# A change to a kernel

A Trainium2 kernel in raw Bass. Each change is traced through the code before it is run; then its result is given, and at the end why.

## The inputs

From the reference program:

~~~python
kernel_name = 'mk_cond_seq_d1_seqx_r2_49be34'
~~~

The reference program's inputs, by name, type and shape:

~~~text
x: float32 [2, 2048, 512]
cond_1024: float32 [2, 512]
L0_cond_norm_g: float32 [512]
L0_cond_norm_b: float32 [512]
L0_cond_Wq: float32 [512, 512]
L0_cond_bq: float32 [512]
L0_cond_Wk: float32 [512, 512]
L0_cond_bk: float32 [512]
L0_cond_Wv: float32 [512, 512]
L0_cond_bv: float32 [512]
L0_cond_emb_W: float32 [512, 1024]
L0_cond_emb_b: float32 [1024]
L0_cond_sn_g: float32 [512]
L0_cond_sn_b: float32 [512]
L0_cond_out_W: float32 [512, 512]
L0_cond_out_b: float32 [512]
~~~

## The kernel

This version passes the check below. Parts that the changes do not touch are left out, as marked.

~~~python
import math
from contextlib import ExitStack
import concourse.bass as bass
from concourse import mybir
F32 = mybir.dt.float32
F16 = mybir.dt.float16
I32 = mybir.dt.int32
ALU = mybir.AluOpType
ACT = mybir.ActivationFunctionType
AX = mybir.AxisListType
P = 128
HEADS = 16
EPS = 1e-5
Z_SCALE = 256.0
EK_SHIFT = 15 * math.log(2.0)
TOP = 8192.0
EXPONENT = 0x7F800000
GUESS = 0x5F3759DF - (1 << 22) - (1 << 31)
X_STEPS = 16
Y_STEPS = 9
LOWEST = -3.4028234e38
def linear_attention_block(nc, x, cond, norm_g, norm_b, Wq, bq, Wk, bk, Wv, bv, emb_W, emb_b,
                           sn_g, sn_b, out_W, out_b, out):
    B, T, D = x.shape
    C = D // P
    DH = D // HEADS
    HC = P // DH
    NP = T // (2 * P)
    YW = HC * (DH + 1)
    NR = (2 + B) * C
    x_v = x.rearrange("b (i p u) c -> (b i) p u c", p=P, u=2)
    out_v = out.rearrange("b (i p u) c -> (b i) p u c", p=P, u=2)
    def chunked(w):
        return w.rearrange("(j p) n -> p j n", p=P)
    def rows(v):
        return v.rearrange("(j p) -> j p", p=P)
    with ExitStack() as ctx:
        def sb(name, shape, dt=F32):
            return ctx.enter_context(nc.sbuf_tensor(name, shape, dt))
        def sem(name):
            return ctx.enter_context(nc.semaphore(name))
# ... lines 42 to 45 left out
        NB = 3 + 4 * B
        wide = sb("wide", [P, NB, D])
        kb_row, qb_row, vb_row = wide[:, 0, :], wide[:, 1, :], wide[:, 2, :]
        def batch_row(kind, b):
            return wide[:, 3 + 4 * b + kind, :]
        MUL, ADD, GOB, GATE = range(4)
        ident = sb("ident", [P, P])
        ident16 = sb("ident16", [P, P], F16)
        ones = sb("ones", [P, P])
        z256 = sb("z256", [P, 1])
        cols = sb("cols", [P, NR])
        prm = sb("prm", [NR, P])
        silu2 = sb("silu2", [P, B * C])
        silu_t = sb("silu_t", [P, B * C])
        size_c = sb("size_c", [P, C])
        stat = sb("stat", [P, 3])
        stat_m = sb("stat_m", [1, 1])
        norm_top = sb("norm_top", [P, 2, C])
        pow2 = sb("pow2", [P, 3 + B])
        top_r = sb("top_r", [P, 3 + B])
        bound = sb("bound", [B, 2])
        bound_d = sb("bound_d", [B, B])
        inv_k, inv_q = sb("inv_k", [P, 1]), sb("inv_q", [P, 1])
        inv_o = sb("inv_o", [P, B])
        zh = sb("zh", [P, 2 * NP, D], F16)
        zl = sb("zl", [P, 2 * NP, D], F16)
        zT = sb("zT", [P, 2 * NP, 2, C, P], F16)
        k_all = sb("k_all", [P, NP, 2, D])
        x_in = sb("x_in", [P, 4, 2, D])
        z_sb = sb("z_sb", [P, 2, 2, D])
        bn6 = sb("bn6", [P, 2, 6])
        mv = sb("mv", [P, 2, 2])
        half_v = sb("half_v", [P, 2])
        root = sb("root", [P, 2, 2])
        root_t = sb("root_t", [P, 2])
        z_nmr = sb("z_nmr", [P, 2, 2])
        acc = sb("acc", [P, 2, D])
        m_col = sb("m_col", [P, C])
        m_diag = sb("m_diag", [P, C, P])
        m_row = m_diag[:, :, :].rearrange("p j c -> p (j c)")
        ek = sb("ek", [P, 2, 2, D])
        ekh, ekl = (x_in[:, n, :, :].rearrange("p u c -> p (u c)").bitcast(F16)
                    .rearrange("p (a u c) -> p a u c", a=2, u=2) for n in (2, 3))
        r_s = sb("r_s", [P, C])
        ctx_bd = sb("ctx_bd", [P, C, HC, DH + 1])
        q_sb = sb("q_sb", [P, 2, 2, D])
        q_max = sb("q_max", [P, 2, 2, HEADS])
        eqT = sb("eqT", [P, 2, C, P])
        r_q = sb("r_q", [P, 2, HEADS])
        y_bn6 = sb("y_bn6", [P, 2, 6])
        y_mv = sb("y_mv", [P, 2, 2])
        y_half_v = sb("y_half_v", [P, 2])
        y_root = sb("y_root", [P, 2, 2])
        y_root_t = sb("y_root_t", [P, 2])
        spot = sb("spot", [P, 2, 1])
        y_nmr = sb("y_nmr", [P, 2, 2])
        gT = ek[:, :, :, :].rearrange("p a u c -> p (a u) c")
        y_sb = ek
        spare = k_all[:, :, :, :].rearrange("p i u c -> p (i u c)")
        PAIR = 2 * D
        t_sb = spare[:, 0:PAIR].rearrange("p (u c) -> p u c", u=2)
        sT = spare[:, PAIR:2 * PAIR].bitcast(F16).rearrange("p (s u j c) -> p s u j c", s=2, u=2, j=C)
        fo = spare[:, 2 * PAIR:4 * PAIR].rearrange("p (a u c) -> p a u c", a=2, u=2)
        xr = spare[:, 4 * PAIR:8 * PAIR].rearrange("p (a u c) -> p a u c", a=4, u=2)
        wk_raw, wo_raw = (spare[:, n * C * D:(n + 1) * C * D].rearrange("p (j n) -> p j n", j=C) for n in range(2))
        wq_raw = wk_raw
        SNG, SNB, OUTB, COND, EMBB, EMB = 3, 4, 5, 6, 7, 9
        emb_front = ek[:, :, :, :].rearrange("p a u c -> p (a u) c").rearrange("p (j h) c -> p j (h c)", h=2)
        emb_back = q_sb[:, :, :, :].rearrange("p a u c -> p (a u) c").rearrange("p (j h) c -> p j (h c)", h=2)
        scratch = nc.dram_tensor("rows_scratch", [B, 4 * D], F32, kind="Internal").ap()
        ps = ctx.enter_context(nc.psum_tensor("ps", [P, 8, D], F32))
        ps16 = ps[:, :, :].bitcast(F16)
        Q_BANK, K_BANK, EQT_BANK, Y_BANK, OUT_BANK, ST_BANK = 0, 2, 2, 4, 6, 7
        G_BANK, M_BANK, CTX_BANK = 2, 6, 6
        names = """prm_in bias_in rows_in x_in_done wk_in wq_in wv_in wo_in emb_in const_ready prm_T cols_ready
            silu_ready silu2_ready emb_done emb_kept scr_out wide_in stat_ready statT stat_max_done
            stat_b bias_done bias_ready wk_hi w_scaled w_high wk_ready w_ready wv_ready row_step bound_diag bound_b
            scales_ready setup_step x_stats x_step stat_ready_z z_ready zh_ready zl_ready t_done zT_ready
            k_done k_ready kmax_done kT_done mdiag_ready mrow_done mrow_ready acc_cleared
            ksub_first exp_tile ekh_first ekl_first ksub_done exp_done ekh_ready ekl_ready s_done g_pair s_sum gT_ready
            ctx_done ctx_step ctx_ready
            q_done q_evac qmax_done qsub_done qexp_done eqT_done eqT_ready y_done y_ready y_stats y_step
            ystat_ready gated n_ready mul_ready h_ready tanh_ready s_ready sT_done sh_ready sl_ready o_done
            fin_ready xr_in xg_ready out_ready stored rq_step last_gated last_ready""".split()
        S = {n: sem(n) for n in names}
        block = ctx.enter_context(nc.Block())
        first_q = [0 if b == 0 else 2 for b in range(B)]
        def starts(g, n):
            return isinstance(g, int) and g < n
        def is_last(g, u):
            return isinstance(g, int) and (g, u) == (B * NP - 1, 1)
        def ahead(i, g, u, n):
            return i + (u + n) // 2, g + (u + n) // 2, (u + n) % 2
        def lives(i):
            return not isinstance(i, int) or 0 <= i < NP
        def over_tiles(eng, b, peel, step):
            first = b * NP
            for u in range(-1, 2 * peel):
                step(u // 2, first + u // 2, u % 2)
            with eng.Fori(peel, NP - 3) as i:
                for u in range(2):
                    step(i, i + first, u)
        def over_pairs(eng, b, peel, end, step):
            first = b * NP
            peeled = peel if b == 0 else 0
            for i in range(peeled):
                step(i, first + i)
            with eng.Fori(peeled, end) as i:
                step(i, i + first)
        @block.sync
        def _(sp):
            sp.dma_start(x_in[:, 0, :, :], x_v[0]).then_inc(S["x_in_done"], 16)
            sp.dma_start(wk_raw, chunked(Wk)).then_inc(S["wk_in"], 16)
            for n in range(1, 4):
                sp.wait_ge(S["x_in_done"], 16 * n)
                sp.dma_start(x_in[:, n, :, :], x_v[n]).then_inc(S["x_in_done"], 16)
            sp.dma_start(emb_front, chunked(emb_W)[:, 0:2, :]).then_inc(S["emb_in"], 16)
            sp.dma_start(emb_back, chunked(emb_W)[:, 2:4, :]).then_inc(S["emb_in"], 16)
            sp.dma_start(wv[:, :, :], chunked(Wv)).then_inc(S["wv_in"], 16)
            def load_x(g):
                sp.wait_ge(S["x_in_done"], 16 * g)
                if not starts(g, 4):
                    sp.wait_ge(S["z_ready"], 2 * g - 6)
                sp.dma_start(x_in[:, g % 4, :, :], x_v[g]).then_inc(S["x_in_done"], 16)
            def load_residual(g):
                if not starts(g, 1):
                    sp.wait_ge(S["xr_in"], 16 * g)
                sp.dma_start(xr[:, g % 4, :, :], x_v[g]).then_inc(S["xr_in"], 16)
            def store(g):
                if not starts(g, 1):
                    sp.wait_ge(S["stored"], 16 * g)
                if is_last(g, 1):
                    sp.wait_ge(S["out_ready"], 2 * g + 1)
                    sp.dma_start(out_v[g][:, 0, :], fo[:, g % 2, 0, :]).then_inc(S["stored"], 16)
                    sp.wait_ge(S["last_ready"], 1)
                    sp.dma_start(out_v[g][:, 1, :], fo[:, g % 2, 1, :]).then_inc(S["stored"], 16)
                else:
                    sp.wait_ge(S["out_ready"], 2 * g + 2)
                    sp.dma_start(out_v[g], fo[:, g % 2, :, :]).then_inc(S["stored"], 16)
            for b in range(B):
                first = b * NP
                for i in range(4 if b == 0 else 6, NP):
                    load_x(first + i)
                if b + 1 < B:
                    load_x(first + NP)
                    load_x(first + NP + 1)
                if b == 0:
                    sp.wait_ge(S["ksub_first"], 1)
                    sp.wait_ge(S["ksub_done"], 2)
                    sp.dma_start(wq_raw, chunked(Wq)).then_inc(S["wq_in"], 16)
                    sp.wait_ge(S["ksub_done"], 4)
                    sp.dma_start(wo_raw, chunked(out_W)).then_inc(S["wo_in"], 16)
                    sp.wait_ge(S["bound_diag"], 1)
                    sp.dma_start(scratch.rearrange("b (r n) -> b r n", n=D),
                                 wide[0:B, SNG:SNG + 4, :]).then_inc(S["scr_out"], 16)
                    sp.wait_ge(S["scr_out"], 16)
                    sp.dma_start(wide[:, 3:NB, :].rearrange("p n c -> p (n c)"),
                                 scratch.rearrange("b r -> (b r)").rearrange("(o r) -> o r", o=1)
                                 .broadcast_to([P, 4 * B * D])).then_inc(S["wide_in"], 16)
                sp.wait_ge(S["ksub_done"], first + NP)
                for i in range(4):
                    load_residual(first + i)
                if b + 1 < B:
                    sp.wait_ge(S["g_pair"], first + NP)
                    load_x(first + NP + 2)
                    load_x(first + NP + 3)
                    load_x(first + NP + 4)
                    load_x(first + NP + 5)
                def step(i, g):
                    store(g)
                    load_residual(g + 4)
                over_pairs(sp, b, 1, NP - 4, step)
                for i in range(NP - 4, NP):
                    store(first + i)
            sp.wait_ge(S["stored"], 16 * B * NP + 16)
        @block.gpsimd
        def _(pool):
            pool.memset(ident[:, :], 0.0).then_inc(S["const_ready"], 1)
            pool.memset(ones[:, :], 1.0).then_inc(S["const_ready"], 1)
            pool.wait_ge(S["const_ready"], 2)
            pool.affine_select(out=ident[:, :], in_=ident[:, :], compare_op=ALU.not_equal, fill=1.0, base=0,
                               pattern=[[-1, P]], channel_multiplier=1).then_inc(S["const_ready"], 1)
            pool.wait_ge(S["const_ready"], 3)
            pool.tensor_copy(ident16[:, :], ident[:, :]).then_inc(S["const_ready"], 1)
            def low_z(g, i):
                pool.wait_ge(S["zh_ready"], g + 1)
                pool.tensor_tensor(zl[:, bass.ts(i, 2), :], z_sb[:, g % 2, :, :], zh[:, bass.ts(i, 2), :],
                                   ALU.subtract).then_inc(S["zl_ready"], 1)
            def modulation_rows():
                def row(n):
                    return wide[0:B, n, :]
                def link(n, out_row, a, c, op):
                    pool.tensor_tensor(out_row, a, c, op).then_inc(S["row_step"], 1)
                    pool.wait_ge(S["row_step"], n)
                pool.wait_ge(S["rows_in"], 80)
                pool.wait_ge(S["emb_kept"], 1)
                link(1, wide[0:B, EMB:EMB + 2, :], wide[0:B, EMB:EMB + 2, :], wide[0:B, EMBB:EMBB + 2, :], ALU.add)
                link(2, row(EMB), row(EMB), ones[0:B, 0:1].broadcast_to([B, D]), ALU.add)
                link(3, row(SNG), row(SNG), row(EMB), ALU.mult)
                link(4, row(SNB), row(SNB), row(EMB), ALU.mult)
                link(5, row(SNB), row(SNB), row(EMB + 1), ALU.add)
                link(6, row(OUTB), row(OUTB), row(COND), ALU.mult)
            def sub_max(g, i):
                if not starts(g, 2):
                    pool.wait_ge(S["s_done"], g - 1)
                    pool.wait_ge(S["ekl_ready"], g - 1)
                pool.tensor_tensor(ek[:, g % 2, :, :], k_all[:, i, :, :],
                                   m_row.rearrange("p (o c) -> p o c", o=1).broadcast_to([P, 2, D]),
                                   ALU.subtract).then_inc(S["ksub_done"], 1)
            def split_low(w, raw, n):
                pool.wait_ge(S["w_high"], n)
                pool.tensor_tensor(w[:, 1, :, :], raw, w[:, 0, :, :], ALU.subtract).then_inc(S["w_ready"], 1)
            def sub_q_max(g, u):
                pool.wait_ge(S["qmax_done"], 2 * g + u + 1)
                q = q_sb[:, g % 2, u, :].rearrange("p (h d) -> p h d", d=DH)
                m = q_max[:, g % 2, u, :].rearrange("p (h o) -> p h o", o=1)
                pool.tensor_tensor(q, q, m.broadcast_to([P, HEADS, DH]), ALU.subtract).then_inc(S["qsub_done"], 1)
            def modulate(g, u, b):
                pool.wait_ge(S["n_ready"], 2 * g + u + 1)
                y = y_sb[:, g % 2, u, :]
                pool.tensor_tensor(y, y, batch_row(MUL, b), ALU.mult).then_inc(S["mul_ready"], 1)
            def residual(g, u, b):
                pool.wait_ge(S["xr_in"], 16 * g + 16)
                r = xr[:, g % 4, u, :]
                pool.tensor_tensor(r, r, batch_row(GOB, b), ALU.add).then_inc(S["xg_ready"], 1)
            def add_residual(g, u, b):
                pool.wait_ge(S["fin_ready"], 2 * g + u + 1)
                pool.tensor_tensor(fo[:, g % 2, u, :], fo[:, g % 2, u, :], batch_row(GATE, b),
                                   ALU.mult).then_inc(S["gated"], 1)
                pool.wait_ge(S["wide_in"], 16)
                pool.wait_ge(S["gated"], 2 * g + u + 1)
                pool.wait_ge(S["xg_ready"], 2 * g + u + 1)
                pool.tensor_tensor(fo[:, g % 2, u, :], fo[:, g % 2, u, :], xr[:, g % 4, u, :],
                                   ALU.add).then_inc(S["out_ready"], 1)
            for b in range(B):
                first = b * NP
                if b == 0:
                    for n in range(3):
                        low_z(n, n)
                    pool.memset(acc[:, :, :], LOWEST).then_inc(S["acc_cleared"], 1)
                with pool.Fori(3, NP) as i:
                    low_z(i + first, i)
                pool.wait_ge(S["kT_done"], b + 1)
                pool.memset(acc[:, :, :], 0.0).then_inc(S["acc_cleared"], 1)
                pool.wait_ge(S["mrow_ready"], b + 1)
                if b > 0:
                    pool.wait_ge(S["ctx_done"], b)
                else:
                    pool.wait_ge(S["emb_done"], 2)
                pool.tensor_tensor(ek[:, first % 2, 1, :], k_all[:, 0, 1, :], m_row,
                                   ALU.subtract).then_inc(S["ksub_done"], 1)
                sub_max(first + 1, 1)
                if b + 1 < B:
                    for i in range(2, NP):
                        sub_max(first + i, i)
                        if i == 3:
                            modulation_rows()
# ... lines 303 to 337 left out
        def _(act):
# ... lines 339 to 351 left out
            def keep_out(g, u, b):
                act.wait_ge(S["o_done"], 2 * g + u + 1)
                if u == 0 and not starts(g, 2):
                    act.wait_ge(S["stored"], 16 * g - 16)
                act.activation(fo[:, g % 2, u, :], ps[:, OUT_BANK, :], ACT.Identity,
                               scale=inv_o[:, b:b + 1]).then_inc(S["fin_ready"], 1)
            def normalise_z(g):
                act.wait_ge(S["stat_ready_z"], g + 1)
                if not starts(g, 2):
                    act.wait_ge(S["zl_ready"], g - 1)
                for u in range(2):
                    act.activation(z_sb[:, g % 2, u, :], x_in[:, g % 4, u, :], ACT.Identity,
                                   bias=z_nmr[:, g % 2, u:u + 1],
                                   scale=root[:, g % 2, u:u + 1]).then_inc(S["z_ready"], 1)
            def high_z(g, i):
                act.wait_ge(S["z_ready"], 2 * g + 2)
                act.activation(zh[:, bass.ts(i, 2), :], z_sb[:, g % 2, :, :], ACT.Copy).then_inc(S["zh_ready"], 1)
            def keep_zT(g, i, u):
                if u == 0:
                    act.wait_ge(S["t_done"], 2 * g + 2)
                act.activation(zT[:, 2 * i + u, :, :, :].rearrange("p s j c -> p (s j c)"), ps16[:, Q_BANK + u, :],
                               ACT.Copy).then_inc(S["zT_ready"], 1)
            def exp_k(g, b):
                act.wait_ge(S["ksub_done"], g + 1)
                e = ek[:, g % 2, :, :]
                act.activation(e, e, ACT.Exp).then_inc(S["exp_done"], 1)
                act.wait_ge(S["exp_done"], g - b)
                if not starts(g, 2):
                    act.wait_ge(S["g_pair"], g - 1)
                act.activation(ekh[:, g % 2, :, :], e, ACT.Copy).then_inc(S["ekh_ready"], 1)
            def exp_q(g, u):
                act.wait_ge(S["qsub_done"], 2 * g + u + 1)
                q = q_sb[:, g % 2, u, :]
                act.activation(q, q, ACT.Exp).then_inc(S["qexp_done"], 1)
            def keep_eqT(g, u):
                act.wait_ge(S["eqT_done"], 2 * g + u + 1)
                if not starts(g, 1):
                    act.wait_ge(S["y_done"], 2 * g + u - 1)
                act.activation(eqT[:, u, :, :].rearrange("p j c -> p (j c)"), ps[:, EQT_BANK + u, :],
                               ACT.Copy).then_inc(S["eqT_ready"], 1)
            def normalise_y(g, u):
                act.wait_ge(S["ystat_ready"], 2 * g + u + 1)
                y = y_sb[:, g % 2, u, :]
                act.activation(y, y, ACT.Identity, bias=y_nmr[:, g % 2, u:u + 1],
                               scale=y_root[:, g % 2, u:u + 1]).then_inc(S["n_ready"], 1)
            def tanh_h(g, u):
                act.wait_ge(S["cols_ready"], 1)
                act.wait_ge(S["h_ready"], 2 * g + u + 1)
                act.activation(t_sb[:, u, :], y_sb[:, g % 2, u, :], ACT.Tanh, scale=0.5).then_inc(S["tanh_ready"], 1)
            def high_s(g, u, b):
                act.wait_ge(S["sT_done"], 2 * g + u + 1)
                if not starts(g, 1):
                    act.wait_ge(S["o_done"], 2 * g + u - 1)
                act.activation(sT[:, 0, u, :, :].rearrange("p j c -> p (j c)"), ps[:, ST_BANK, :], ACT.Identity,
                               scale=top_r[:, 3 + b:4 + b]).then_inc(S["sh_ready"], 1)
# ... lines 407 to 432 left out
                def step_a(i, g):
                    if not (b > 0 and isinstance(i, int)):
                        for u in range(2):
                            keep_zT(g + 1, i + 1, u)
                    normalise_z(g + 3)
                    high_z(g + 3, i + 3)
# ... lines 439 to 531 left out
        def _(dve):
            def newton_square(y, half, tmp):
                return dve.scalar_tensor_tensor(out=tmp, in0=y, scalar=y, in1=half, op0=ALU.mult, op1=ALU.mult)
            def newton_root(y, tmp):
                return dve.scalar_tensor_tensor(out=y, in0=tmp, scalar=-1.5, in1=y, op0=ALU.add, op1=ALU.mult)
            def first_guess(y, half):
                return dve.tensor_scalar(y.bitcast(I32), half.bitcast(I32), -0.5, float(GUESS), ALU.mult, ALU.add)
            def stats_x(g, u):
                dve.wait_ge(S["x_in_done"], 16 * g + 16)
                if not starts(g, 1):
                    dve.wait_ge(S["x_step"], X_STEPS * g - X_STEPS + 2)
                dve.bn_stats(bn6[:, u, :], x_in[:, g % 4, u, :]).then_inc(S["x_stats"], 1)
            def aggregate_x(g):
                if not starts(g, 1):
                    dve.wait_ge(S["stat_ready_z"], g)
                dve.wait_ge(S["x_stats"], 2 * g + 2)
                dve.memset(root_t[:, :], 0.0)
                for u in range(2):
                    dve.bn_aggr(mv[:, u, :], bn6[:, u, :]).then_inc(S["x_step"], 1)
            def halve_x(g):
                dve.wait_ge(S["x_step"], X_STEPS * g + 2)
                dve.tensor_scalar(half_v[:, :], mv[:, :, 1], EPS, 0.5 / Z_SCALE ** 2, ALU.add,
                                  ALU.mult).then_inc(S["x_step"], 1)
            def guess_x(g):
                if not starts(g, 2):
                    dve.wait_ge(S["z_ready"], 2 * g - 2)
                dve.wait_ge(S["x_step"], X_STEPS * g + 3)
                first_guess(root[:, g % 2, :], half_v[:, :]).then_inc(S["x_step"], 1)
            def square_x(g, n):
                dve.wait_ge(S["x_step"], X_STEPS * g + 4 * n + 4)
                for u in range(2):
                    newton_square(root[:, g % 2, u:u + 1], half_v[:, u:u + 1],
                                  root_t[:, u:u + 1]).then_inc(S["x_step"], 1)
            def root_x(g, n):
                dve.wait_ge(S["x_step"], X_STEPS * g + 4 * n + 6)
                for u in range(2):
                    newton_root(root[:, g % 2, u:u + 1], root_t[:, u:u + 1]).then_inc(S["x_step"], 1)
            def finish_x(g):
                dve.wait_ge(S["x_step"], X_STEPS * g + 16)
                dve.scalar_tensor_tensor(out=z_nmr[:, g % 2, :], in0=mv[:, :, 0], scalar=-1.0,
                                         in1=root[:, g % 2, :], op0=ALU.mult,
                                         op1=ALU.mult).then_inc(S["stat_ready_z"], 1)
            def front_start(g):
                for u in range(2):
                    stats_x(g, u)
                aggregate_x(g)
                halve_x(g)
                guess_x(g)
            def front_end(g):
                for n in range(3):
                    square_x(g, n)
                    root_x(g, n)
                finish_x(g)
            def front(g):
                front_start(g)
                front_end(g)
            def keep_k(g, i, u):
                bank = K_BANK + 2 * (g % 2) + u
                dve.wait_ge(S["k_done"], 2 * g + u + 1)
                dve.scalar_tensor_tensor(out=k_all[:, i, u, :], in0=ps[:, bank, :], scalar=inv_k[:, 0:1],
                                         in1=kb_row, op0=ALU.mult, op1=ALU.add).then_inc(S["k_ready"], 1)
            def running_max(g, i, u):
                dve.wait_ge(S["k_ready"], 2 * g + u + 1)
                if not starts(g, 1):
                    dve.wait_ge(S["kmax_done"], 2 * g + u - 1)
                dve.tensor_tensor(acc[:, u, :], acc[:, u, :], k_all[:, i, u, :], ALU.max).then_inc(S["kmax_done"], 1)
            def split_ek(g):
                dve.wait_ge(S["ekh_ready"], g + 1)
                if not starts(g, 2):
                    dve.wait_ge(S["g_pair"], g - 1)
                dve.tensor_tensor(ekl[:, g % 2, :, :], ek[:, g % 2, :, :], ekh[:, g % 2, :, :],
                                  ALU.subtract).then_inc(S["ekl_ready"], 1)
                if not starts(g, 1):
                    dve.wait_ge(S["s_done"], g)
                dve.tensor_tensor(acc[:, :, :], acc[:, :, :], ek[:, g % 2, :, :], ALU.add).then_inc(S["s_done"], 1)
            def keep_q(g, u):
                dve.wait_ge(S["q_done"], 2 * g + u + 1)
                if not starts(g, 2):
                    dve.wait_ge(S["eqT_done"], 2 * g + u - 3)
                dve.scalar_tensor_tensor(out=q_sb[:, g % 2, u, :], in0=ps[:, Q_BANK + u, :], scalar=inv_q[:, 0:1],
                                         in1=qb_row, op0=ALU.mult, op1=ALU.add).then_inc(S["q_evac"], 1)
            def max_q(g, u):
                dve.wait_ge(S["q_evac"], 2 * g + u + 1)
                dve.tensor_reduce(q_max[:, g % 2, u, :], q_sb[:, g % 2, u, :].rearrange("p (h d) -> p h d", d=DH),
                                  AX.X, ALU.max).then_inc(S["qmax_done"], 1)
            both = ps[:, Y_BANK:Y_BANK + 2, 0:2 * YW].rearrange("p a (h d) -> p a h d", d=DH + 1)
            def invert_sum(g, u):
                dve.wait_ge(S["y_done"], 2 * g + u + 1)
                dve.reciprocal(r_q[:, u, :].rearrange("p (a h o) -> p a h o", a=2, o=1),
                               both[:, :, :, DH:DH + 1]).then_inc(S["rq_step"], 1)
            def keep_y(g, u):
                dve.wait_ge(S["rq_step"], 2 * g + u + 1)
                if not starts(g, 2):
                    dve.wait_ge(S["sT_done"], 2 * g + u - 3)
                dve.tensor_tensor(y_sb[:, g % 2, u, :].rearrange("p (a h d) -> p a h d", a=2, d=DH),
                                  both[:, :, :, 0:DH],
                                  r_q[:, u, :].rearrange("p (a h o) -> p a h o", a=2, o=1)
                                  .broadcast_to([P, 2, HEADS // 2, DH]), ALU.mult).then_inc(S["y_ready"], 1)
            def stats_y(g, u):
                dve.wait_ge(S["y_ready"], 2 * g + u + 1)
                dve.memset(spot[:, u, 0:1], 0.0)
                dve.bn_stats(y_bn6[:, u, :], y_sb[:, g % 2, u, :]).then_inc(S["y_stats"], 1)
            def y_at(g, u):
                return g * (2 * Y_STEPS) + u * Y_STEPS
            def aggregate_y(g, u):
                dve.wait_ge(S["y_stats"], 2 * g + u + 1)
                dve.memset(y_root_t[:, u:u + 1], 0.0)
                dve.bn_aggr(y_mv[:, u, :], y_bn6[:, u, :]).then_inc(S["y_step"], 1)
            def halve_y(g, u):
                dve.wait_ge(S["y_step"], y_at(g, u) + 1)
                dve.tensor_scalar(y_half_v[:, u:u + 1], y_mv[:, u, 1:2], EPS, 0.5, ALU.add,
                                  ALU.mult).then_inc(S["y_step"], 1)
            def guess_y(g, u):
                dve.wait_ge(S["y_step"], y_at(g, u) + 2)
                first_guess(y_root[:, g % 2, u:u + 1], y_half_v[:, u:u + 1]).then_inc(S["y_step"], 1)
            def square_y(g, u, n):
                dve.wait_ge(S["y_step"], y_at(g, u) + 2 * n + 3)
                newton_square(y_root[:, g % 2, u:u + 1], y_half_v[:, u:u + 1],
                              y_root_t[:, u:u + 1]).then_inc(S["y_step"], 1)
            def root_y(g, u, n):
                dve.wait_ge(S["y_step"], y_at(g, u) + 2 * n + 4)
                newton_root(y_root[:, g % 2, u:u + 1], y_root_t[:, u:u + 1]).then_inc(S["y_step"], 1)
            def finish_y(g, u):
                dve.wait_ge(S["y_step"], y_at(g, u) + 9)
                dve.scalar_tensor_tensor(out=y_nmr[:, g % 2, u:u + 1], in0=y_mv[:, u, 0:1], scalar=-1.0,
                                         in1=y_root[:, g % 2, u:u + 1], op0=ALU.mult,
                                         op1=ALU.mult).then_inc(S["ystat_ready"], 1)
            def shift_h(g, u, b):
                dve.wait_ge(S["mul_ready"], 2 * g + u + 1)
                y = y_sb[:, g % 2, u, :]
                dve.tensor_tensor(y, y, batch_row(ADD, b), ALU.add).then_inc(S["h_ready"], 1)
            def silu_h(g, u):
                dve.wait_ge(S["tanh_ready"], 2 * g + u + 1)
                y = y_sb[:, g % 2, u, :]
                dve.scalar_tensor_tensor(out=y, in0=t_sb[:, u, :], scalar=1.0, in1=y, op0=ALU.add,
                                         op1=ALU.mult).then_inc(S["s_ready"], 1)
            def low_s(g, u, b):
                dve.wait_ge(S["sh_ready"], 2 * g + u + 1)
                dve.scalar_tensor_tensor(out=sT[:, 1, u, :, :].rearrange("p j c -> p (j c)"), in0=ps[:, ST_BANK, :],
                                         scalar=top_r[:, 3 + b:4 + b],
                                         in1=sT[:, 0, u, :, :].rearrange("p j c -> p (j c)"), op0=ALU.mult,
                                         op1=ALU.subtract).then_inc(S["sl_ready"], 1)
            def finish_out(g, u, b):
                dve.wait_ge(S["o_done"], 2 * g + u + 1)
                dve.wait_ge(S["stored"], 16 * g - 16)
                dve.scalar_tensor_tensor(out=fo[:, g % 2, u, :], in0=ps[:, OUT_BANK, :], scalar=inv_o[:, b:b + 1],
                                         in1=batch_row(GATE, b), op0=ALU.mult,
                                         op1=ALU.mult).then_inc(S["last_gated"], 1)
                dve.wait_ge(S["last_gated"], 1)
                dve.wait_ge(S["xg_ready"], 2 * g + u + 1)
                dve.tensor_tensor(fo[:, g % 2, u, :], fo[:, g % 2, u, :], xr[:, g % 4, u, :],
                                  ALU.add).then_inc(S["last_ready"], 1)
            done = [0]
            def link(ins):
                done[0] += 1
                ins.then_inc(S["setup_step"], 1)
                dve.wait_ge(S["setup_step"], done[0])
            front(0)
            dve.wait_ge(S["prm_T"], 1)
            dve.tensor_copy(cols[:, :], ps[:, 7, 0:NR]).then_inc(S["cols_ready"], 1)
            dve.wait_ge(S["cols_ready"], 1)
            dve.wait_ge(S["silu_ready"], 1)
            dve.scalar_tensor_tensor(out=silu2[:, :], in0=silu_t[:, :], scalar=1.0, in1=cols[:, 2 * C:NR],
                                     op0=ALU.add, op1=ALU.mult).then_inc(S["silu2_ready"], 1)
            def size_weight(n, raw, came, scaled):
                dve.wait_ge(came, 16)
                link(dve.tensor_reduce(size_c[:, :], raw, AX.X, ALU.max, apply_absolute_value=True))
                if scaled:
                    link(dve.tensor_tensor(size_c[:, :], size_c[:, :], cols[:, 0:C], ALU.mult))
                dve.tensor_reduce(stat[:, n:n + 1], size_c[:, :], AX.X, ALU.max,
                                  apply_absolute_value=True).then_inc(S["stat_ready"], 1)
            def size_all(n):
                dve.wait_ge(S["statT"], n + 1)
                dve.tensor_reduce(stat_m[:, :], ps[0:1, 7, 0:P], AX.X, ALU.max).then_inc(S["stat_max_done"], 1)
            def to_power(src, a, z):
                link(dve.tensor_scalar(pow2[:, a:z], src, 1e-30, None, ALU.max))
                link(dve.tensor_scalar(pow2[:, a:z].bitcast(I32), pow2[:, a:z].bitcast(I32), EXPONENT, None,
                                       ALU.bitwise_and))
                link(dve.reciprocal(top_r[:, a:z], pow2[:, a:z]))
                link(dve.tensor_scalar(top_r[:, a:z], top_r[:, a:z], TOP, None, ALU.mult))
            def scale_weight(n, inv):
                dve.wait_ge(S["stat_b"], n + 1)
                to_power(ps[:, 7, P:P + 1], n, n + 1)
                if inv is not None:
                    link(dve.tensor_scalar(norm_top[:, n, :], cols[:, 0:C], top_r[:, n:n + 1], None, ALU.mult))
                    link(dve.tensor_scalar(inv[:, :], pow2[:, n:n + 1], 1.0 / (TOP * Z_SCALE), None, ALU.mult))
                dve.memset(spot[:, 0, 0:1], 0.0).then_inc(S["scales_ready"], 1)
            size_weight(0, wk_raw, S["wk_in"], True)
            size_all(0)
            scale_weight(0, inv_k)
            front_start(1)
            for j in range(C):
                dve.wait_ge(S["wk_hi"], j + 1)
                last = dve.scalar_tensor_tensor(out=wk[:, 1, j, :], in0=wk_raw[:, j, :],
                                                scalar=norm_top[:, 0, j:j + 1], in1=wk[:, 0, j, :], op0=ALU.mult,
                                                op1=ALU.subtract)
                if 0 < j < C:
                    square_x(1, j - 1)
                    root_x(1, j - 1)
            last.then_inc(S["wk_ready"], 1)
            finish_x(1)
            for n in range(2, 4):
                front(n)
            link(dve.memset(ctx_bd[:, :, :, :], 0.0))
            for r in range(HC):
                last = dve.memset(ctx_bd[r * DH:(r + 1) * DH, :, r, DH:DH + 1], 1.0)
            link(last)
            link(dve.memset(z256[:, :], Z_SCALE))
            dve.wait_ge(S["bias_ready"], 1)
            def bound_silu():
                dve.wait_ge(S["row_step"], 6)
                link(dve.tensor_reduce(bound[:, :], wide[0:B, SNG:SNB + 1, :], AX.X, ALU.max,
                                       apply_absolute_value=True))
                link(dve.scalar_tensor_tensor(out=bound[:, 0:1], in0=bound[:, 0:1], scalar=math.sqrt(D) * 1.01,
                                              in1=bound[:, 1:2], op0=ALU.mult, op1=ALU.add))
                dve.tensor_scalar(bound_d[:, :], ident[0:B, 0:B], bound[:, 0:1], None,
                                  ALU.mult).then_inc(S["bound_diag"], 1)
            def scale_silu():
                dve.wait_ge(S["bound_b"], 1)
                to_power(ps[:, 7, P:P + B], 3, 3 + B)
                for b in range(B):
                    link(dve.scalar_tensor_tensor(out=inv_o[:, b:b + 1], in0=pow2[:, 3 + b:4 + b],
                                                  scalar=0.5 / TOP ** 2, in1=pow2[:, 2:3], op0=ALU.mult,
                                                  op1=ALU.mult))
                dve.memset(spot[:, 1, 0:1], 0.0).then_inc(S["scales_ready"], 1)
            for b in range(B):
                first = b * NP
                dve.wait_ge(S["acc_cleared"], 2 * b + 1)
                for u in range(2):
                    stats_x(first + 4, u)
                for i in range(NP):
                    g = first + i
                    ends, roots, comes = 0 < i and i + 3 < NP, i + 4 < NP, i + 5 < NP
                    if ends:
                        square_x(g + 3, 2)
                    if b > 0 and i == 1:
                        dve.wait_ge(S["o_done"], 2 * first)
                    if b > 0 and i == 2:
                        dve.wait_ge(S["stored"], 16 * first)
                    keep_k(g, i, 0)
                    if ends:
                        root_x(g + 3, 2)
                    keep_k(g, i, 1)
                    if ends:
                        finish_x(g + 3)
                    if roots:
                        aggregate_x(g + 4)
                    running_max(g, i, 0)
                    if roots:
                        halve_x(g + 4)
                    running_max(g, i, 1)
                    if roots:
                        guess_x(g + 4)
                    if comes:
                        stats_x(g + 5, 0)
                    if roots:
                        square_x(g + 4, 0)
                    if comes:
                        stats_x(g + 5, 1)
                    if roots:
                        root_x(g + 4, 0)
                        square_x(g + 4, 1)
                        root_x(g + 4, 1)
                dve.wait_ge(S["kT_done"], b + 1)
                dve.tensor_reduce(m_col[:, :], ps[:, M_BANK:M_BANK + 2, :].rearrange("p u (j t) -> p j u t", j=C),
                                  AX.XY, ALU.max).then_inc(S["ctx_step"], 1)
                dve.wait_ge(S["ctx_step"], 6 * b + 1)
                dve.tensor_tensor(m_diag[:, :, :],
                                  ident[:, :].rearrange("p (o c) -> p o c", o=1).broadcast_to([P, C, P]),
                                  m_col[:, :].rearrange("p (j o) -> p j o", o=1).broadcast_to([P, C, P]),
                                  ALU.mult).then_inc(S["mdiag_ready"], 1)
                dve.wait_ge(S["mrow_done"], b + 1)
                if b > 0:
                    dve.wait_ge(S["ctx_done"], b)
                else:
                    dve.wait_ge(S["emb_done"], 2)
                dve.scalar_tensor_tensor(out=ek[:, first % 2, 0, :], in0=ps[:, M_BANK, :], scalar=EK_SHIFT,
                                         in1=k_all[:, 0, 0, :], op0=ALU.subtract,
                                         op1=ALU.subtract).then_inc(S["ksub_first"], 1)
                dve.tensor_scalar(m_row, ps[:, M_BANK, :], EK_SHIFT, None, ALU.subtract).then_inc(S["mrow_ready"], 1)
                dve.wait_ge(S["acc_cleared"], 2 * b + 2)
                dve.wait_ge(S["ekh_first"], b + 1)
                dve.tensor_tensor(ekl[:, first % 2, 0, :], ek[:, first % 2, 0, :], ekh[:, first % 2, 0, :],
                                  ALU.subtract).then_inc(S["ekl_first"], 1)
                dve.wait_ge(S["ekh_ready"], first + 1)
                dve.tensor_tensor(ekl[:, first % 2, 1, :], ek[:, first % 2, 1, :], ekh[:, first % 2, 1, :],
                                  ALU.subtract).then_inc(S["ekl_ready"], 1)
                dve.tensor_tensor(acc[:, :, :], acc[:, :, :], ek[:, first % 2, :, :], ALU.add).then_inc(S["s_done"], 1)
                split_ek(first + 1)
                if b + 1 < B:
                    for i in range(2, NP):
                        split_ek(first + i)
                        if i in (3, 5):
                            front(first + NP + i // 2 - 1)
                        if i == 2:
                            size_weight(1, wq_raw, S["wq_in"], True)
                        elif i == 3:
                            size_all(1)
                        elif i == 4:
                            scale_weight(1, inv_q)
                            size_weight(2, wo_raw, S["wo_in"], False)
                        elif i == 5:
                            size_all(2)
                        elif i == 6:
                            scale_weight(2, None)
                            bound_silu()
                    scale_silu()
                else:
                    with dve.Fori(2, NP) as i:
                        split_ek(i + first)
                if b == 0:
                    dve.wait_ge(S["bias_ready"], 3)
                for u in range(first_q[b]):
                    keep_q(first, u)
                    max_q(first, u)
                dve.wait_ge(S["g_pair"], first + NP)
                dve.wait_ge(S["s_done"], first + NP)
                dve.tensor_copy(gT[:, 2:4, :], ps[:, G_BANK + 2:G_BANK + 4, :]).then_inc(S["gT_ready"], 1)
                def start_q(t):
                    keep_q(first + t // 2, t % 2)
                    max_q(first + t // 2, t % 2)
                start_q(0 if b == 0 else 2)
                dve.wait_ge(S["s_sum"], b + 1)
                dve.reciprocal(r_s[:, :], ps[:, CTX_BANK + 1, 0:C]).then_inc(S["ctx_step"], 1)
                dve.wait_ge(S["ctx_step"], 6 * b + 2)
                dve.wait_ge(S["ctx_done"], b + 1)
                for r in range(HC):
                    q = slice(r * DH, (r + 1) * DH)
                    last = dve.tensor_tensor(
                        ctx_bd[q, :, r, 0:DH], ps[q, CTX_BANK, :].rearrange("p (j c) -> p j c", j=C)[:, :, q],
                        r_s[q, :].rearrange("p (j o) -> p j o", o=1).broadcast_to([DH, C, DH]), ALU.mult)
                    last.then_inc(S["ctx_step"], 1)
                dve.wait_ge(S["ctx_step"], 6 * b + 6)
                for r in range(HC):
                    q = slice(r * DH, (r + 1) * DH)
                    last = dve.tensor_tensor(
                        ctx_bd[q, :, r, 0:DH], ctx_bd[q, :, r, 0:DH],
                        vb_row[q, :].rearrange("p (j c) -> p j c", j=C)[:, :, q], ALU.add)
                    last.then_inc(S["ctx_ready"], 1)
                def step(i, g, u):
                    i1, g1, u1 = ahead(i, g, u, 1)
                    i2, g2, u2 = ahead(i, g, u, 2)
                    i3, g3, u3 = ahead(i, g, u, 3)
                    i5, g5, u5 = ahead(i, g, u, 5)
                    i0, g0, u0 = ahead(i, g, u, -1)
                    roots = lives(i2)
                    more_q = lives(i5) and not (isinstance(i5, int) and i5 < 2)
                    early = isinstance(i, int) and 2 * i + u <= 0
                    if lives(i1):
                        finish_y(g1, u1)
                    if roots:
                        aggregate_y(g2, u2)
                    if lives(i0):
                        low_s(g0, u0, b)
                    if roots:
                        halve_y(g2, u2)
                    if more_q:
                        keep_q(g5, u5)
                    if roots:
                        guess_y(g2, u2)
                    if lives(i3) and early:
                        invert_sum(g3, u3)
                        keep_y(g3, u3)
                    if more_q and early:
                        max_q(g5, u5)
                    if lives(i1):
                        shift_h(g1, u1, b)
                    if roots:
                        square_y(g2, u2, 0)
                    if more_q and not early:
                        max_q(g5, u5)
                    if roots:
                        root_y(g2, u2, 0)
                    if lives(i3) and not early:
                        invert_sum(g3, u3)
                    if roots:
                        square_y(g2, u2, 1)
                    if lives(i3) and not early:
                        keep_y(g3, u3)
                    if roots:
                        root_y(g2, u2, 1)
                    if lives(i1):
                        silu_h(g1, u1)
                    if roots:
                        square_y(g2, u2, 2)
                    if lives(i3):
                        stats_y(g3, u3)
                    if roots:
                        root_y(g2, u2, 2)
                start_q(1 if b == 0 else 3)
                step(-2, first - 2, 1)
                if b == 0:
                    start_q(2)
                    start_q(3)
                step(-1, first - 1, 0)
                over_tiles(dve, b, 2, step)
                for i in range(NP - 3, NP):
                    for u in range(2):
# ... lines 930 to 941 left out
        def _(pe):
            def three(out_ap, high, low, w, ready=None):
                n = 0
                for s, part in ((0, high), (1, high), (0, low)):
                    for j in range(C):
                        last = pe.matmul(out_ap, part(j), w[:, s, j, :], start=(n == 0), stop=(n == 3 * C - 1))
                        n += 1
                last.then_inc(ready, 1)
            def turn_z(g, i):
                pe.wait_ge(S["zl_ready"], g + 1)
                for u in range(2):
                    for s, z in enumerate((zh, zl)):
                        for j in range(C):
                            last = pe.transpose(ps16[:, Q_BANK + u, (s * C + j) * P:(s * C + j + 1) * P],
                                                z[:, 2 * i + u, j * P:(j + 1) * P], ident16[:, :])
                    last.then_inc(S["t_done"], 1)
            def product_k(g, i, u):
                pe.wait_ge(S["zT_ready"], 2 * g + u + 1)
                if not starts(g, 2):
                    pe.wait_ge(S["k_ready"], 2 * g + u - 3)
                bank = K_BANK + 2 * (g % 2) + u
                three(ps[:, bank, :], lambda j: zT[:, 2 * i + u, 0, j, :], lambda j: zT[:, 2 * i + u, 1, j, :], wk,
                      S["k_done"])
            def product_q(g, i, u):
                if not starts(g, 1):
                    pe.wait_ge(S["q_evac"], 2 * g + u - 1)
                three(ps[:, Q_BANK + u, :], lambda j: zT[:, 2 * i + u, 0, j, :], lambda j: zT[:, 2 * i + u, 1, j, :],
                      wq, S["q_done"])
            def product_g(g, i, start, stop):
                for u in range(2):
                    if not (start and u == 0):
                        pe.wait_ge(S["ekl_ready"], g + 1)
                    for c in range(C):
                        for n, (z, e) in enumerate(((zh, ekh), (zh, ekl), (zl, ekh))):
                            last = pe.matmul(ps[:, G_BANK + c, :], z[:, 2 * i + u, c * P:(c + 1) * P],
                                             e[:, g % 2, u, :], start=start and u == 0 and n == 0,
                                             stop=stop and u == 1 and n == 2)
                last.then_inc(S["g_pair"], 1)
                return last
            def turn_q(g, a, u):
                pe.wait_ge(S["qexp_done"], 2 * g + u + 1)
                if not starts(g, 1):
                    pe.wait_ge(S["eqT_ready"], 2 * g + u - 1)
                for j in range(C):
                    last = pe.transpose(ps[:, EQT_BANK + u, j * P:(j + 1) * P], q_sb[:, a, u, j * P:(j + 1) * P],
                                        ident[:, :])
                last.then_inc(S["eqT_done"], 1)
            def product_y(g, u):
                pe.wait_ge(S["eqT_ready"], 2 * g + u + 1)
                if not (starts(g, 1) and u == 0):
                    pe.wait_ge(S["y_ready"], 2 * g + u)
                for j in range(C):
                    last = pe.matmul(ps[:, Y_BANK + j // 2, (j % 2) * YW:(j % 2 + 1) * YW], eqT[:, u, j, :],
                                     ctx_bd[:, j, :, :].rearrange("p h d -> p (h d)"), start=True, stop=True)
                last.then_inc(S["y_done"], 1)
            def turn_s(g, a, u):
                pe.wait_ge(S["s_ready"], 2 * g + u + 1)
                if not (starts(g, 1) and u == 0):
                    pe.wait_ge(S["sl_ready"], 2 * g + u)
                for j in range(C):
                    last = pe.transpose(ps[:, ST_BANK, j * P:(j + 1) * P], y_sb[:, a, u, j * P:(j + 1) * P],
                                        ident[:, :])
                last.then_inc(S["sT_done"], 1)
            def product_out(g, u):
                pe.wait_ge(S["sl_ready"], 2 * g + u + 1)
                if not (starts(g, 1) and u == 0):
                    pe.wait_ge(S["fin_ready"], 2 * g + u)
                three(ps[:, OUT_BANK, :], lambda j: sT[:, 0, u, j, :], lambda j: sT[:, 1, u, j, :], wo, S["o_done"])
            def turn_size(n):
                pe.wait_ge(S["stat_ready"], n + 1)
                pe.transpose(ps[0:1, 7, 0:P], stat[:, n:n + 1], ident[:, :]).then_inc(S["statT"], 1)
            def spread_size(n):
                pe.wait_ge(S["stat_max_done"], n + 1)
                pe.matmul(ps[:, 7, P:P + 1], ones[0:1, :], stat_m[:, :], start=True, stop=True).then_inc(S["stat_b"], 1)
            def bias_product(n, w, bank):
                for j in range(C):
                    pe.matmul(ps[:, bank, :], cols[:, C + j:C + j + 1].broadcast_to([P, P]), w[:, j, :],
                              start=(j == 0), stop=False)
                pe.matmul(ps[:, bank, :], ones[0:1, :], wide[0:1, n, :], start=False,
                          stop=True).then_inc(S["bias_done"], 1)
            def modulation_product(h):
                for j in range(C):
                    e = emb_front if j < 2 else emb_back
                    last = pe.matmul(ps[0:B, K_BANK + h, :], silu2[:, j:B * C:C],
                                     e[:, j % 2, h * D:(h + 1) * D], start=(j == 0), stop=(j == C - 1))
                last.then_inc(S["emb_done"], 1)
            pe.wait_ge(S["const_ready"], 4)
            pe.wait_ge(S["prm_in"], 48)
# ... lines 1030 to 1038 left out
            for b in range(B):
                first = b * NP
                def step_a(i, g, more=True):
                    product_k(g, i, 0)
                    if more:
                        pe.wait_ge(S["zT_ready"], 2 * g + 2)
                        turn_z(g + 1, i + 1)
                    product_k(g, i, 1)
# ... lines 1047 to 1066 left out
                for u in range(2):
                    for j in range(C):
                        last = pe.transpose(ps[:, M_BANK + u, j * P:(j + 1) * P], acc[:, u, j * P:(j + 1) * P],
                                            ident[:, :])
                last.then_inc(S["kT_done"], 1)
                if b > 0:
                    product_q(first, 0, 1)
# ... lines 1074 to 1113 left out
                for j in range(C):
                    for u in range(2):
                        last = pe.matmul(ps[:, CTX_BANK + 1, j:j + 1], acc[:, u, j * P:(j + 1) * P], z256[:, :],
                                         start=(u == 0), stop=(u == 1))
                last.then_inc(S["s_sum"], 1)
                pe.wait_ge(S["gT_ready"], 2 * b + 2)
                pe.wait_ge(S["wv_ready"], C)
                for j in range(C):
                    for c in range(C):
                        last = pe.matmul(ps[:, CTX_BANK, j * P:(j + 1) * P], gT[:, c, j * P:(j + 1) * P],
                                         wv[:, c, j * P:(j + 1) * P], start=(c == 0), stop=(c == C - 1))
                last.then_inc(S["ctx_done"], 1)
                turn_q(first, 0, 0)
                if b == 0:
                    product_q(first, 0, 1)
                else:
                    turn_q(first, 0, 1)
                    product_q(first + 1, 1, 1)
                pe.wait_ge(S["ctx_ready"], HC * (b + 1))
                product_y(first, 0)
                if b == 0:
# ... lines 1135 to 1189 left out
_INS = ["x", "cond_1024"] + ["L0_cond_" + n for n in (
    "norm_g", "norm_b", "Wq", "bq", "Wk", "bk", "Wv", "bv", "emb_W", "emb_b", "sn_g", "sn_b", "out_W", "out_b")]
def kernel(**inputs):
# ... lines 1193 to 1197 left out
    for name in _INS:
        a = np.ascontiguousarray(inputs[name])
        arrays[f"in_{name}_dram"] = a
        args.append(nc.dram_tensor(f"in_{name}_dram", a.shape, mybir.dt.from_np(a.dtype), kind="ExternalInput").ap())
    shape = arrays["in_x_dram"].shape
    args.append(nc.dram_tensor("out_0_dram", shape, F32, kind="ExternalOutput").ap())
# ... lines 1204 to 1207 left out
~~~

## The check

Each version is built for the chip and then run in the instruction-level simulator with its race detector on. The run must end, and the outputs must be finite and agree with the reference within bounds. A version can fail by a data race, a semaphore race, a deadlock, NaN or inf, wrong values, a read of memory that it has not written, or a refusal by the build. The simulator fills memory that was never written with NaN and refuses most reads of bytes that still belong to an earlier tile. The race detector takes semaphore waits and drains, with what follows from them, as order. Queue order serves between TensorE's matmuls and transposes, except in the row-tile case below; on another engine it does not order a compute instruction's write after an earlier compute instruction's read, whatever the distance. It also counts as data races, when nothing orders them, two engines on one PSUM bank and 32-partition quadrant, reads included; two matmuls from different row tiles of one tiling mode into one bank and quadrant; and two Pool instructions in which different Q7 cores both read or both write the same 16 partitions, the cores being counted from each operand's start partition. A wait on an engine's compute instruction covers its earlier compute instructions. Most reads of SBUF or PSUM bytes last written under another tensor's name are refused, padding included.

## Change 1, to the kernel above

~~~diff
--- before.py
+++ after.py
@@ -126,7 +126,7 @@
             ctx_done ctx_step ctx_ready
             q_done q_evac qmax_done qsub_done qexp_done eqT_done eqT_ready y_done y_ready y_stats y_step
             ystat_ready gated n_ready mul_ready h_ready tanh_ready s_ready sT_done sh_ready sl_ready o_done
-            fin_ready xr_in xg_ready out_ready stored rq_step last_gated last_ready""".split()
+            fin_ready xr_in xg_ready out_ready stored rq_step last_gated last_ready bd_cleared""".split()
         S = {n: sem(n) for n in names}
         block = ctx.enter_context(nc.Block())
         first_q = [0 if b == 0 else 2 for b in range(B)]
@@ -227,6 +227,12 @@
                                pattern=[[-1, P]], channel_multiplier=1).then_inc(S["const_ready"], 1)
             pool.wait_ge(S["const_ready"], 3)
             pool.tensor_copy(ident16[:, :], ident[:, :]).then_inc(S["const_ready"], 1)
+            pool.memset(z256[:, :], Z_SCALE).then_inc(S["bd_cleared"], 1)
+            pool.memset(ctx_bd[:, :, :, :], 0.0).then_inc(S["bd_cleared"], 1)
+            for r in range(HC):
+                pool.wait_ge(S["bd_cleared"], 2 + r)
+                pool.memset(ctx_bd[r * DH:(r + 1) * DH, :, r, DH:DH + 1], 1.0).then_inc(S["bd_cleared"], 1)
+            pool.wait_ge(S["bd_cleared"], 2 + HC)
             def low_z(g, i):
                 pool.wait_ge(S["zh_ready"], g + 1)
                 pool.tensor_tensor(zl[:, bass.ts(i, 2), :], z_sb[:, g % 2, :, :], zh[:, bass.ts(i, 2), :],
@@ -732,11 +738,6 @@
             finish_x(1)
             for n in range(2, 4):
                 front(n)
-            link(dve.memset(ctx_bd[:, :, :, :], 0.0))
-            for r in range(HC):
-                last = dve.memset(ctx_bd[r * DH:(r + 1) * DH, :, r, DH:DH + 1], 1.0)
-            link(last)
-            link(dve.memset(z256[:, :], Z_SCALE))
             dve.wait_ge(S["bias_ready"], 1)
             def bound_silu():
                 dve.wait_ge(S["row_step"], 6)
@@ -854,6 +855,7 @@
                 dve.wait_ge(S["s_sum"], b + 1)
                 dve.reciprocal(r_s[:, :], ps[:, CTX_BANK + 1, 0:C]).then_inc(S["ctx_step"], 1)
                 dve.wait_ge(S["ctx_step"], 6 * b + 2)
+                dve.wait_ge(S["bd_cleared"], 2 + HC)
                 dve.wait_ge(S["ctx_done"], b + 1)
                 for r in range(HC):
                     q = slice(r * DH, (r + 1) * DH)
~~~

### Trace

1. Hunks in order.
   - Names: one semaphore, `bd_cleared`, is added.
   - Pool: after the `ident16` copy come a memset of `z256`, a memset of the whole `ctx_bd`, HC memsets of the ones column, each behind a wait, and a closing wait.
   - DVE setup: the `ctx_bd` memset, the ones memsets, the `z256` memset and three `link` calls on `setup_step` go.
   - DVE context part: a wait `bd_cleared >= 2 + HC` stands before the first write into `ctx_bd`.

2. Sizes. The `gT` and `z256` products and the transposes are consistent with D = 512, giving C = 4, DH = 512/16 = 32 and HC = 128/32 = 4. `ctx_bd` is [128, 4, 4, 33] fp32. The final count of `bd_cleared` is 1 + 1 + 4 = 6, and both closing waits ask for 2 + 4 = 6. No later instruction increments it, so repeating the DVE wait for each b is harmless.

3. Can a `bd_cleared` wait be met by the wrong increments? At r = 0 the wait is for 2, and only the `z256` and full `ctx_bd` memsets have been issued, so both are needed. At r = 1 the wait is 3, which needs the r = 0 memset. At r = 3 it is 5. The closing value 6 needs all six. No wait has an alternative set of increments.

4. Q7 cores. The Trainium skill's GPSIMD page says that consecutive Pool instructions are no barrier between cores. The full memset has cores 2 and 3 on partitions 32–63. The r = 1 memset starts at 32, so counted from its start cores 0 and 1 write them. `pool.wait_ge(S["bd_cleared"], 2 + r)` stands between the two, and covers the earlier `ident16` copy as well. For r = 3, cores 0 and 1 write partitions 96–127, again after a wait. The next full-width instruction, `low_z(0, 0)`, follows `pool.wait_ge(S["bd_cleared"], 2 + HC)`. Every change of core assignment has a wait.

5. Operand legality. Pool memsets SBUF fp32 here, not PSUM. The slice `ctx_bd[r * DH:(r + 1) * DH, :, r, DH:DH + 1]` starts at 0, 32, 64 or 96 and has 4 elements with a step of 132 on each partition, within its row. Nothing here needs new space.

6. Who orders the PE read of `z256`? Formerly DVE wrote it. PE runs `turn_z`, which waits `zl_ready >= g + 1`. That increment comes from `low_z`, issued after Pool saw `bd_cleared` at 6. The `z256` product comes after the K phase, so the read is ordered by `zl_ready`.

7. `ctx_bd` on DVE: columns 0:32 of the diagonal blocks are written after the new wait for 6, so Pool's zeroing cannot land later. PE's `product_y` waits `ctx_ready >= HC * (b + 1)`, which comes from DVE after that wait. Hence PE sees zeros, ones and values. The ones column is at index 32, outside `0:DH`, so no later write touches it.

8. Did the removed links carry other order? `link` counts with `done[0]`, so later `setup_step` waits shift by three consistently on DVE. `keep_k(0, 0, 0)` writes `k_all`, the bytes of `wk_raw`, which DVE read in the `wk[:, 1, j, :]` loop. Is that write after read still covered? `root_x(1, 2)` is issued after the j = 3 read, and `finish_x(1)` waits `x_step >= 32`, which includes it. That wait covers all four reads.

9. The statistics scratch after `front(3)`: `stats_x(4, u)` waits `x_step >= 64 - 16 + 2 = 50`, the two `bn_aggr` of g = 3, so `bn6` may be rewritten. `aggregate_x(4)` waits `stat_ready_z >= 4`, from `finish_x(3)`, before touching `root_t` and `mv`. `half_v` follows through `x_step`. `size_c` and `pow2` of the first weight were covered by the links in `scale_weight(0, inv_k)`. Nothing relied on the removed links.

10. Deadlock? Pool's new waits depend only on Pool. `acc_cleared`, `zl_ready` and the rest merely come later. DVE's wait for 6 is satisfied well before the context part. The left-out DVE, ACT and PE lines could name `z256` or `setup_step`, but nothing printed suggests a dependence.

11. Weighing: the counts, core assignments, both readers and the removed waits all close. The riskiest access is the ones memset with shifted cores at r = 1 to 3, closed by `pool.wait_ge(S["bd_cleared"], 2 + r)`. Next is PE's read of `z256`, closed by `zl_ready`. A pass is forecast.

Verdict before the run: it passes the check (chance of passing: 93 in 100).

### Result

The version passed the check.

## Why change 1 passed

A near version failed with a data race:

~~~text
RaceCondition: Serialization hazard (Pool instruction with Q7 core 0 writing SBUF partitions 32-47 then Pool instruction with Q7 core 2 writing SBUF partitions 32-47): the earlier instruction is Pool instruction #13 and engine Pool is only synchronized with Pool instructions through #11 when the current instruction issues; two Q7 cores both reading, or both writing, the same 16 SBUF partitions at the same time can corrupt data and hang the Pool engine (seen on trn2 hardware). Make the Pool engine wait for the earlier instruction's completion before it issues the current one.
Earlier instruction:
[cut]
~~~

From that version to this one:

~~~diff
--- before.py
+++ after.py
@@ -230,7 +230,8 @@
             pool.memset(z256[:, :], Z_SCALE).then_inc(S["bd_cleared"], 1)
             pool.memset(ctx_bd[:, :, :, :], 0.0).then_inc(S["bd_cleared"], 1)
-            pool.wait_ge(S["bd_cleared"], 2)
             for r in range(HC):
+                pool.wait_ge(S["bd_cleared"], 2 + r)
                 pool.memset(ctx_bd[r * DH:(r + 1) * DH, :, r, DH:DH + 1], 1.0).then_inc(S["bd_cleared"], 1)
+            pool.wait_ge(S["bd_cleared"], 2 + HC)
             def low_z(g, i):
                 pool.wait_ge(S["zh_ready"], g + 1)
~~~

The new ones memsets start at partitions 0, 32, 64 and 96. The settled rule is that Q7 cores count from the operand's start partition, so cores 0 and 1 serve each of them. At r = 1, core 0 writes partitions 32–47, which belong to core 2 in any full-width instruction from partition 0.

The place most easily broken is the exit from the loop. The next full-width Pool instruction is the subtract in `low_z`. Its own wait, on `zh_ready`, says nothing about Pool's memsets. `pool.wait_ge(S["bd_cleared"], 2 + HC)` closes this: all six increments must have arrived.

The near version had no wait after the loop, only `pool.wait_ge(S["bd_cleared"], 2)` before it. Its message fits: Pool was synchronized through #11, likely the full `ctx_bd` memset, and #13 is likely the r = 1 memset. The later core 2 write is likely the first `low_z`. The loop memsets use disjoint 32-partition groups, so they do not collide with each other. The entry side was already covered by the wait for 2.

The rule comes from the message and the stated check; the Trainium skill's GPSIMD page supports it by saying that consecutive Pool instructions are no barrier between cores.

For data, DVE waits for 6 before filling `ctx_bd`. PE follows through `ctx_ready`, and through `zl_ready` for `z256`.

The trace in hindsight. The forecast was right. Step 4 decided it: it names the changed core assignment and closes the exit with the wait for 2 + HC before `low_z(0, 0)`.

Step 11 misplaces the risk: "at r = 1 to 3, closed by `pool.wait_ge(S["bd_cleared"], 2 + r)`". On the entry side the wait for 2 at r = 0 already covers the full memset, and the four ones memsets touch disjoint partitions. The near run points to the exit, closed by the wait for 6.

The other counts hold: 6 increments, three removed links, waits of 32 and 50 on `x_step`. Step 10 leaves a doubt over left-out lines; the passing run settles it for the simulator only. A chip run is not run.

To carry over. When Pool memsets starting at a partition other than 0 are added, check for a completion wait both before them and between them and the next Pool instruction whose cores map differently onto those partitions.
